# A change to a kernel

A Trainium2 kernel in raw Bass. Each change is traced through the code before it is run; then its result is given, and at the end why.

## The inputs

From the reference program:

~~~python
kernel_name = 'mk_gnn_ffn_d2_gnn_r8_9b8a14'
~~~

The reference program's inputs, by name, type and shape:

~~~text
x: float32 [1250, 512]
src: int32 [40000]
dst: int32 [40000]
L0_gnn_Ws_self: float32 [3, 512, 512]
L0_gnn_Ws_neigh: float32 [3, 512, 512]
L0_gnn_bs: float32 [3, 512]
L0_ffn_gate_w: float32 [16, 512]
L0_ffn_expert_bias: float32 [16]
L0_ffn_shared_gate_up: float32 [1024, 512]
L0_ffn_shared_down: float32 [512, 512]
L0_ffn_expert_gate_up: float32 [16, 1024, 512]
L0_ffn_expert_down: float32 [16, 512, 512]
L1_gnn_norm1_g: float32 [512]
L1_gnn_norm1_b: float32 [512]
L1_gnn_norm2_g: float32 [512]
L1_gnn_norm2_b: float32 [512]
L1_gnn_W_conv: float32 [512, 512]
L1_gnn_b_conv: float32 [512]
L1_gnn_Wq: float32 [512, 512]
L1_gnn_Wk: float32 [512, 512]
L1_gnn_Wv: float32 [512, 512]
L1_gnn_Wo: float32 [512, 512]
L1_gnn_proj: float32 [256, 64]
L1_ffn_input_patterns: float32 [256, 512]
L1_ffn_process_input_weights: float32 [1024, 256]
L1_ffn_process_values: float32 [1024, 256]
L1_ffn_output_input_weights: float32 [256, 256]
L1_ffn_output_patterns: float32 [256, 512]
~~~

## The kernel

This version passes the check below. Parts that the changes do not touch are left out, as marked.

~~~python
from contextlib import ExitStack
import concourse.bass as bass
import concourse.mybir as mybir
F32 = mybir.dt.float32
F32R = mybir.dt.float32r
BF16 = mybir.dt.bfloat16
FP16 = mybir.dt.float16
I32 = mybir.dt.int32
U32 = mybir.dt.uint32
ALU = mybir.AluOpType
ACT = mybir.ActivationFunctionType
AX = mybir.AxisListType
N_TOK, D = 1250, 512
TP = 125
NT = N_TOK // TP
KD = D // 128
# ... lines 17 to 55 left out
    def up(self):
        self.n += 1
        return 1
def build(nc, a):
    with ExitStack() as ctx:
        def sb(name, shape, dt=F32):
            return ctx.enter_context(nc.sbuf_tensor("sb_" + name, shape, dt))[:]
        def sem(name):
            return ctx.enter_context(nc.semaphore(name))
# ... lines 65 to 68 left out
        x_res = sb("x_res", [TP, NT, D])
# ... lines 70 to 73 left out
        htok, htok_r = sb_twice("htok", [TP, NT, D])
        htok_flat = htok.rearrange("p t n -> p (t n)")
        hT_conv, hT_conv_r = sb_twice("hT_conv", [128, KD * N_TOK + KD * D])
        hT = hT_conv[:, 0:KD * N_TOK].rearrange("p (k n) -> p k n", k=KD)
        w_conv = hT_conv[:, KD * N_TOK:].rearrange("p (k n) -> p k n", k=KD)
        z_reg, z_reg_r = sb_twice("z_reg", [128, NT * D])
        w_reg, w_reg_r = sb_twice("w_reg", [128, 2, 6 * 1024])
        w_conv_flat = w_conv.rearrange("p k n -> p (k n)")
        blk = sb("blk", [128, 3584])
        ident = sb("ident", [128, 128])
# ... lines 84 to 91 left out
        z_last = sb("z_last", [TP, D], F32R)
# ... lines 93 to 110 left out
        before = sb("before", [TP, TP], BF16)
# ... lines 112 to 119 left out
        psum = ctx.enter_context(nc.psum_tensor("psum", [128, 8, 512], F32))
        rows_dram = nc.dram_tensor("rows", [N_TOK, D], F32).ap()
        list_dram = nc.dram_tensor("slot_tokens", [N_SLOTS, 1], I32).ap()
        outs_dram = nc.dram_tensor("slot_outs", [N_SLOTS, D], F32).ap()
# ... lines 124 to 130 left out
        dst_f, neg_lo, key0, key, gap = (blk[0:TP, 1536 + n * ECH:1536 + (n + 1) * ECH] for n in range(5))
        sq_lo = [blk[0:TP, 3136 + n * 188:3136 + (n + 1) * 188].bitcast(BF16)[:, 0:3 * TP].rearrange(
# ... lines 133 to 146 left out
        TAIL = D - KD * TP
        self_tail = w_conv_flat[0:TP, 1928:1928 + NT * TAIL].rearrange("p (t n) -> p t n", t=NT)
        deg_row = blk[0:1, 1536:1536 + N_TOK]
        above = [v[0:TP].bitcast(BF16)[:, 0:N_TOK] for v in (w_conv_flat[:, 0:625], blk[:, 2800:3425])]
        w_flat = w_reg.rearrange("p s n -> p (s n)")
        w_gnn = w_flat.rearrange("p (m k n) -> p m k n", m=6, k=KD)
        bias_rows = blk[0:TP, 0:N_GNN * D].rearrange("p (l d) -> p l d", d=D)
        self_sum = blk[0:TP, 1536:2560].rearrange("p (l d) -> p l d", d=D)
        node_row = blk[0:TP, 2560:3584].rearrange("p (r d) -> p r d", d=D)
        normed = w_reg[0:TP, 1, 0:4 * D].rearrange("p (r n) -> p r n", r=4)
        HALF_T = NT // 2
        z_hi_rows = [z_reg_r[0:TP, i * D:(i + 1) * D] for i in range(NT)]
        z_lo_rows = [htok_r[:, i, :] for i in range(NT)]
        count_ring = [hT_conv_r[0:TP, KD * N_TOK + n * HALF_T * TP:KD * N_TOK + (n + 1) * HALF_T * TP] for n in range(3)]
        rt = blk[0:TP, 16:16 + 2400]
        zero_list = blk[:, 2600:2600 + N_SLOTS // 128].bitcast(I32)
        zero_rows = blk[:, 2660:3172]
# ... lines 164 to 197 left out
        tab_i = blk[0:1, 3230:3230 + TAB].bitcast(I32)
        shared_steps = [(o, w, f) for o, w in TOK_CHUNKS for f in range(KD)]
        xg = blk[:, 0:512]
        xgT = blk[:, 512:1024].rearrange("p (k n) -> p k n", k=KD)
        hid = blk[:, 1024:1536]
        hidT = blk[:, 1536:2048].rearrange("p (k n) -> p k n", k=KD)
        silg = blk[:, 2048:2560].rearrange("p (h n) -> p h n", h=2)
        y_blk = blk[:, 2560:3072]
        idx_all = blk[:, 3072:3072 + UNITS - PER_BLOCK + 1].bitcast(I32)
        idx = blk[:, 3228:3229].bitcast(I32)
        LAST_SLOT = 2
        a_slots = (1, 0)
        def expert_slot(slot):
            return w_reg[:, slot, :] if slot < LAST_SLOT else hT_conv[:, 0:6 * 1024]
        def expert_views(slot):
            w = expert_slot(slot)
            return (w[:, 0:W_UP].rearrange("p (k n) -> p k n", k=KD),
                    w[:, W_UP:].rearrange("p (k n) -> p k n", k=KD))
# ... lines 216 to 223 stand in the diff
        ones_w = blk[:, 3076:3201]
        half = blk[:, 3202:3204]
        s3 = blk[:, 3204:3584]
        qk = [w_reg[:, 0, 2048 + n * 1024:3072 + n * 1024].rearrange("p (f n) -> p f n", f=KD) for n in range(2)]
        qf = w_reg[:, 0, 4096:5120].rearrange("p (r t m) -> p r t m", r=2, t=2)
        kf = w_reg[:, 0, 5120:6144].rearrange("p (r t m) -> p r t m", r=2, t=2)
        qfT = w_reg[:, 1, 1040:1552].rearrange("p (m n) -> p m n", m=2)
        conv_lo_rows = [w_reg_r[0:TP, 1, 1552 + i * D:1552 + (i + 1) * D] for i in range(NT - 2)] + [
            sil_r.rearrange("p h n -> p (h n)")[0:TP, 0:D], z_last]
        conv_ring = [hT_conv_r[0:TP, n * HALF_T * TP:(n + 1) * HALF_T * TP] for n in range(4)]
        v_ext = w_reg[:, 1, 0:1040].rearrange("p (t h d) -> p t h d", t=2, h=HEADS)
        attnT = w_reg[:, 0, 4096:6096].rearrange("p (k n) -> p k n", k=KD)
        sq = [w_reg[:, 1, 2576 + n * 1024:3600 + n * 1024].rearrange("p (f n) -> p f n", f=KD) for n in range(2)]
        h_attn = w_reg[0:TP, 0, 2048:4096].rearrange("p (t d) -> p t d", d=D)
        diag = s3[:, 0:32].rearrange("p (q t h) -> p q t h", q=2, t=2)
        k_max = s3[:, 32:40]
        k_max8, k_diag = s3[0:HEADS, 40:41], s3[0:HEADS, 41:49]
        ones8 = s3[0:HEADS, 49:177]
        k_bias = s3[:, 180:196].rearrange("p (t h) -> p t h", t=2)
        q_max = s3[:, 196:212].rearrange("p (t h) -> p t h", t=2)
        q_bias = s3[:, 212:228].rearrange("p (t h) -> p t h", t=2)
        rden = s3[:, 228:244].rearrange("p (t h) -> p t h", t=2)
        bst = s3[:, 250:322].rearrange("p (k c s) -> p k c s", k=KD, c=3)
        bmv = s3[:, 322:330].rearrange("p (k s) -> p k s", k=KD)
# ... lines 248 to 256 stand in the diff
        inv_root_m = M_FEAT ** -0.5
        w_pv = w_conv_flat.rearrange("p (k n) -> p k n", n=D_PV)
        w_oi_flat = z_reg[:, 2500:3012]
        w_oi_r = w_oi_flat.rearrange("p (k n) -> p k n", k=2)
        w_pi = w_reg[:, 0, 2048:4096].rearrange("p (k n) -> p k n", k=2)
        w_ip = w_reg[:, 0, 4096:5120].rearrange("p (k n) -> p k n", k=KD)
        w_op = w_reg[:, 0, 5120:6144].rearrange("p (k n) -> p k n", k=2)
        actsT = z_reg[:, 0:2 * N_TOK].rearrange("p (k n) -> p k n", k=2)
# ... lines 265 to 274 left out
        ch = blk[0:TP, 0:400]
# ... lines 276 to 281 left out
        bad_i = blk[0:1, 400:400 + NT].bitcast(I32)
        ones_col = blk[0:TP, 420:421]
        top_s = blk[0:TP, 424:432]
        ld_edges, ld_x, ld_w0, ld_w1, ld_router = (sem("ld_" + n) for n in ("edges", "x", "w0", "w1", "router"))
        ld_shared_up, ld_shared_down = (sem("ld_shared_" + n) for n in ("up", "down"))
        ld_up = [sem(f"ld_slot{n}_up") for n in range(3)]
        ld_down = [sem(f"ld_slot{n}_down") for n in range(3)]
        ld_wconv, ld_qkv, ld_wo, ld_proj, ld_norms, ld_last, ld_values = (
            sem("ld_" + n) for n in ("wconv", "qkv", "wo", "proj", "norms", "last", "values"))
        rows_stored = [sem(f"rows_stored{n}") for n in range(4)]
        list_zeroed, outs_filled, list_scattered = (sem(n) for n in ("list_zeroed", "outs_filled", "list_scattered"))
        ld_take = [sem(f"ld_take{r}") for r in range(NT)]
        out_stored = sem("out_stored")
        v_own, g_own = (sem(n) for n in ("vector_own", "pool_own"))
        edge_pool, edge_vec, dst_turned, runs_spread = (
            sem(n) for n in ("edge_pool", "edge_vec", "dst_turned", "runs_spread"))
        IDENT, IOTAS, WIN_IOTA, TURNS, A_ZERO = 2, 4, 5, 7, 8
        CONSTS, DST_F, NEG_LO, KEY0, REACH, KEY = 5, 6, 7, 8, 11, 13
        lo_squared, lo_ready, hot_ready, adj_mm, adj_added = (
            sem(n) for n in ("lo_squared", "lo_ready", "hot_ready", "adj_mm", "adj_added"))
        adj_whole, above_seen, flag_mm, flag_ready = (
            sem(n) for n in ("adj_whole", "above_seen", "flag_mm", "flag_ready"))
        deg_mm, deg_in, deg_turned, self_in, bias_added = (
            sem(n) for n in ("deg_mm", "deg_in", "deg_turned", "self_in", "bias_added"))
        ln_moments, ln_std, ln_out = (sem(n) for n in ("ln_moments", "ln_std", "ln_out"))
        turned, hT_in = sem("turned"), sem("hT_in")
        z_mm, z_hi, z_lo = (sem(n) for n in ("z_mm", "z_hi", "z_lo"))
        counts_in, half_mm = (sem(n) for n in ("counts_in", "half_mm"))
        self_mm, neigh_mm, self_added, node_sum, x_gnn = (
            sem(n) for n in ("self_mm", "neigh_mm", "self_added", "node_sum", "x_gnn"))
        route_pool, route_pe, route_act, route_vec = (sem("route_" + n) for n in ("pool", "pe", "act", "vec"))
# ... lines 313 to 316 left out
        gate_mm, up_mm, sil_ready, hid_s_ready, down_mm, x_shared = (
            sem(n) for n in ("gate_mm", "up_mm", "sil_ready", "hid_s_ready", "down_mm", "x_shared"))
        s_pass, s_idx, s_col, s_row, s_out = (
            sem(n) for n in ("gather_may_go", "idx_in", "idx_column", "rows_in", "block_out"))
        s_xt, s_xe, s_gu, s_sil, s_hid, s_ht, s_he, s_dn, s_y = (sem(n) for n in (
            "x_turned", "x_copied", "gate_up", "silu", "hidden", "hid_turned", "hid_copied", "down", "block_y"))
        slot_free, stored, experts_over, take_added = (
            sem(n) for n in ("slot_free", "blocks_stored", "experts_over", "take_added"))
        qkv_mm, qk_in, v_in, sq_ready = (sem(n) for n in ("qkv_mm", "qk_in", "v_in", "sq_ready"))
        prep_pe, prep_vec, bn_var, bn_std, xn_ready = (
            sem(n) for n in ("prep_pe", "prep_vec", "bn_var", "bn_std", "xn_ready"))
        XN_COEF = KD + 1
        DIAG_MM, KM_MM, KMAX_TURNED, K_BIAS_MM = 1, 9, 10, 11
        MEAN_W, HALF, V_ONES, DIAG, KM_READ, K_MAX8, K_DIAG, K_BIAS = 1, 4, 5, 6, 14, 15, 17, 19
        head_pe, head_vec, head_act = (sem("head_" + n) for n in ("pe", "vec", "act"))
# ... lines 332 to 341 stand in the diff
        thr_guess, thr_refined, thr_final, counted_a, counted_b, counted_c = (
            sem(n) for n in ("thr_guess", "thr_refined", "thr_final", "counted_a", "counted_b", "counted_c"))
        neg_ready, bad_ready, bad_mm, bad_in, exp_ready = (
            sem(n) for n in ("neg_ready", "bad_ready", "bad_mm", "bad_in", "exp_ready"))
        weighed, w_inv_ready, w_turned, wT_in, agg_mm, agg_in = (
            sem(n) for n in ("weighed", "w_inv_ready", "w_turned", "wT_in", "agg_mm", "agg_in"))
# ... lines 348 to 356 stand in the diff
                ins = e.matmul(out, l, r, start=(n == 0), stop=(n == len(pairs) - 1))
            return ins
        def tile(i):
            return slice(i * TP, (i + 1) * TP)
        def vec_moments(e, n, i):
            e.bn_stats(stats[:, i, :], x_res[:, i, :]).then_inc(v_own, v.up())
            e.wait_ge(v_own, v.n)
            e.bn_aggr(mv[:, i, :], stats[:, i, :]).then_inc(ln_moments, 1)
# ... lines 365 to 371 left out
        def vec_normed(e, n, i, out):
            e.wait_ge(v_own, rstd_step[i])
            e.tensor_scalar(out, x_res[:, i, :], mv[:, i, 0:1], rstd[:, i:i + 1],
                            ALU.subtract, ALU.mult).then_inc(ln_out, 1)
        def pe_turn(e, src, b):
            for k in range(KD):
                ins = e.transpose(psum[:, b, k * TP:(k + 1) * TP], src[:, k * 128:(k + 1) * 128], ident[0:TP, 0:TP])
            ins.then_inc(turned, 1)
        def act_turned(e, i, b, func=None):
            view = psum[:, b, 0:KD * TP].rearrange("p (k n) -> p k n", k=KD)
            if func is None:
                e.copy(hT[:, :, tile(i)], view).then_inc(hT_in, 1)
            else:
                e.activation(hT[:, :, tile(i)], view, func).then_inc(hT_in, 1)
# ... lines 386 to 396 left out
        def of_tiles(t, s, first=0, last=NT):
            return [first + t - s] if 0 <= t - s < last - first else []
        v, g_ = Count(), Count()
# ... lines 400 to 439 left out
        def sync(e):
            e.dma_start(src_i, a["src"]).then_inc(ld_edges, 16)
            e.dma_start(dst_i, a["dst"]).then_inc(ld_edges, 16)
            e.dma_start(x_res[0:112], x_dram[0:112]).then_inc(ld_x, 16)
            e.dma_start(x_res[112:TP], x_dram[112:TP]).then_inc(ld_x, 16)
            e.dma_start(blk[0:TP, 0:N_GNN * D], a["L0_gnn_bs"].partition_broadcast(TP)).then_inc(ld_w0, 16)
            e.dma_start(w_flat[:, 0:2 * KD * D], a["w_gnn"][:, 0:2 * KD * D]).then_inc(ld_w0, 16)
            e.dma_start(w_flat[:, 2 * KD * D:], a["w_gnn"][:, 2 * KD * D:]).then_inc(ld_w1, 16)
            e.dma_start(gate_w.rearrange("p k n -> p (k n)"), a["L0_ffn_gate_w"]).then_inc(ld_router, 16)
            e.dma_start(bias16, a["L0_ffn_expert_bias"].partition_broadcast(TP)).then_inc(ld_router, 16)
            e.wait_ge(z_lo, 3 * NT)
            e.dma_start(w_reg[:, 0, 0:W_UP], a["w_shared"][:, 0:W_UP]).then_inc(ld_shared_up, 16)
            e.dma_start(w_reg[:, 0, W_UP:], a["w_shared"][:, W_UP:]).then_inc(ld_shared_down, 16)
            for i in range(NT):
                e.wait_ge(ln_out, NT + i + 1)
# ... lines 455 to 479 left out
            e.dma_start(w_reg[:, 1, :], a["w_qkv"]).then_inc(ld_qkv, 16)
            e.wait_ge(experts_over, 1)
            e.wait_ge(stored, 1)
            for h in range(2):
                e.dma_start(projT[h * 64:h * 64 + 64, :], a["projT"]).then_inc(ld_proj, 16)
            e.dma_start(n1[:, 0, :], a["L1_gnn_norm1_g"]).then_inc(ld_proj, 16)
            e.dma_start(n1[:, 1, :], a["L1_gnn_norm1_b"]).then_inc(ld_proj, 16)
            e.wait_ge(take_added, TOP_K * NT)
# ... lines 488 to 495 stand in the diff
            e.dma_start(w_conv_flat, a["w_values"]).then_inc(ld_values, 16)
            e.wait_ge(neigh_mm, 4 * NT)
            e.dma_start(w_oi_flat, a["w_oi"]).then_inc(ld_values, 16)
            for i in range(NT):
                e.wait_ge(x_last, i + 1)
                e.dma_start(o_dram[i], x_res[:, i, :]).then_inc(out_stored, 16)
            e.wait_ge(out_stored, 16 * NT)
# ... lines 503 to 521 left out
        def gpsimd(e):
            e.memset(ident, 0.0).then_inc(edge_pool, 1)
            e.wait_ge(edge_pool, 1)
            e.affine_select(out=ident, in_=ident, compare_op=ALU.not_equal, fill=1.0, base=0, pattern=[[-1, 128]],
# ... lines 526 to 562 left out
            e.memset(xg, 0.0).then_inc(g_own, g_.up())
            turns, end = turns_of(e)
            e.wait_ge(g_own, g_.n)
# ... lines 566 to 574 left out
                pool_rest(e, rest_a, g + whole, unit + whole * PER_BLOCK)
            with e.Fori(turns, end) as turn:
                pool_rest(e, rest_of(e, T_B, turn), block_at(e, turn), first_of(e, T_B, turn))
            total = block_at(e, end)
            e.wait_ge(s_xt, total + 1)
            e.sem_inc(s_pass, 1)
            pool_gather(e, total, DUMMY, UNIT)
            e.wait_ge(stored, 1)
# ... lines 583 to 596 stand in the diff
                   allow_small_or_imprecise_dtypes=True).then_inc(chosen_pool, 1)
            for i in range(NT):
                e.wait_ge(thr_final, i + 1)
                if i >= 2:
                    e.wait_ge(counted_c, i - 1)
                    e.wait_ge(bad_ready, i - 1)
                e.tensor_scalar(below[:, i % 2, :], acts[:, i, :], thr[:, i:i + 1], None, ALU.is_lt).then_inc(chosen_pool, 1)
                e.wait_ge(chosen_pool, BELOW + 2 * i)
                e.tensor_tensor(rest[:, i % 2, :], below[:, i % 2, :], acts[:, i, :], ALU.mult).then_inc(chosen_pool, 1)
        def act_z_hi(e, l, i, b):
            e.wait_ge(z_mm, l * NT + i + 1)
            e.copy(z_hi_rows[i], psum[0:TP, b, :]).then_inc(z_hi, 1)
        def act_counts(e, l, i):
            for h in range(2):
# ... lines 611 to 616 left out
                e.copy(counts_at(l, n), adj[:, h * HALF_T:(h + 1) * HALF_T, tile(i)]).then_inc(counts_in, 1)
        def act_self(e, i):
            e.wait_ge(self_mm, i + 1)
            e.copy(self_view(i), psum[0:TP, 5, 0:KD * TP].rearrange("p (k n) -> p k n", k=KD)).then_inc(self_in, 1)
            e.copy(self_tail[:, i, :], psum[0:TP, 5, KD * TP:D]).then_inc(self_in, 1)
# ... lines 622 to 627 left out
        def act_copy_rows(e, g):
            e.wait_ge(s_xt, g + 2)
            e.copy(xgT.rearrange("p k n -> p (k n)"), psum[:, 0, :]).then_inc(s_xe, 1)
        def act_block(e, g, unit):
# ... lines 632 to 637 left out
            e.copy(y_blk, psum[:, 5, :]).then_inc(s_y, 1)
            e.wait_ge(s_y, g + 2)
            e.dma_start(outs_dram[bass.ds(unit_of(e, unit) * UNIT, SLOTS), :], y_blk).then_inc(s_out, 16)
        def act_unit(e, g, unit):
# ... lines 642 to 646 left out
            e.copy(y_blk[:, 0:128], psum[:, 5, 0:128]).then_inc(s_y, 1)
# ... lines 648 to 653 left out
        def act_signs(e, i, t, done):
            e.activation(junk[:, 0 if t >= NT else 1, :], acts[:, i, :], ACT.Sign, bias=thr[:, i:i + 1], scale=-1.0,
# ... lines 656 to 661 left out
        def act_bad(e, i):
            e.wait_ge(bad_mm, i + 1)
            e.copy(bad_i[:, i:i + 1], psum[0:1, 0, 0:1]).then_inc(bad_in, 1)
# ... lines 665 to 669 left out
        def act_projected(e, n):
            if n < 4:
                e.wait_ge(qkv_mm, n + 1)
                e.mul(qk[n // 2][:, 2 * (n % 2):2 * (n % 2) + 2, :].rearrange("p f n -> p (f n)"),
                      psum[:, n, :], scale).then_inc(qk_in, 1)
            else:
                e.wait_ge(qkv_mm, 6)
                e.copy(v_ext[:, n - 4, :, 0:DH],
# ... lines 678 to 693 left out
        def act_head_products(e, h):
# ... lines 695 to 697 left out
            e.copy(qfT.rearrange("p m n -> p (m n)"), psum[:, 5, :]).then_inc(head_act, 1)
        def scalar(e):
            e.wait_ge(edge_vec, NEG_LO)
            e.wait_ge(edge_pool, IOTAS)
            for t in range(STEPS):
                if t < STATIC_RUNS:
                    if t >= 2:
                        e.wait_ge(lo_ready, t - 1)
                    for j in range(3):
                        c = RUN * t + j
                        e.activation(sq_lo[t % 2][:, j, :], neg_iota, ACT.Square, bias=neg_lo[:, c:c + 1],
                                     scale=-1.0).then_inc(lo_squared, 1)
                if 1 <= t <= STATIC_RUNS:
# ... lines 711 to 714 left out
                    e.activation(hot_lo[r % 2][:, 0:3, :], sq_lo[r % 2], ACT.Relu, bias=1.0,
                                 scale=-1.0).then_inc(lo_ready, 1)
# ... lines 717 to 734 left out
            for n, (o, w) in enumerate(TOK_CHUNKS):
                e.wait_ge(deg_mm, 1)
                e.copy(deg_row[:, o:o + w], psum[0:1, n, 0:w]).then_inc(deg_in, 1)
# ... lines 738 to 758 left out
            e.dma_start(outs_dram[FILL_FROM:, :].rearrange("(b p) d -> p b d", p=SLOTS),
                        zero_rows.unsqueeze(1).to_broadcast([128, (N_SLOTS - FILL_FROM) // SLOTS, D])).then_inc(outs_filled, 16)
            e.wait_ge(x_gnn, NT)
            for c, (o, w) in enumerate(TOK_CHUNKS):
                e.wait_ge(route_pe, c + 1)
                e.copy(logits_t[:, o:o + w], psum[0:N_EXP, c % 2, 0:w]).then_inc(route_act, 1)
# ... lines 765 to 803 left out
            for k in range(2, KD):
                e.activation(hT[:, k, :], hT[:, k, :], ACT.Identity, bias=bsh[:, k:k + 1],
                             scale=bsc[:, k:k + 1]).then_inc(xn_ready, 1)
# ... lines 807 to 823 left out
            for i in range(4):
                e.wait_ge(ha_mm, i + 1)
                e.copy(h_attn[:, i, :], psum[0:TP, 2 + i, :]).then_inc(ha_in, 1)
            act_counts(e, 3, NT - 1)
            for i in range(NT):
                e.wait_ge(centered, i + 1)
                if i >= LEAD:
                    e.wait_ge(sq_summed, i - LEAD + 1)
# ... lines 832 to 843 stand in the diff
                for i in of_tiles(t, 3):
                    e.wait_ge(ln_coef, i + 1)
                    e.activation(htok[:, i, :], x_res[:, i, :], ACT.Identity, bias=norm_shift[:, i:i + 1],
                                 scale=rstd[:, i:i + 1]).then_inc(ln_out, 1)
                for i in of_tiles(t, 4):
                    e.wait_ge(turned, 5 * NT + i + 1)
                    act_turned(e, i, i % 6)
            for n in range(6):
# ... lines 852 to 854 left out
            e.wait_ge(x_two, NT + 1)
# ... lines 856 to 879 left out
            for t in range(EARLY, NT + 5):
                for i in of_tiles(t, 3):
                    if i >= 2:
                        e.wait_ge(agg_mm, i - 1)
                    for g in range(2):
                        e.wait_ge(w_turned, 2 * i + g + 1)
                        e.copy(wT[:, i % 2, 4 * g:4 * g + 4, :],
                               psum[:, 1 + g, 0:4 * TP].rearrange("p (k n) -> p k n", k=4)).then_inc(wT_in, 1)
                for i in of_tiles(t, 4):
# ... lines 889 to 891 left out
                    e.copy(aggT[:, i % 2], psum[:, 4, 0:2 * TP].rearrange("p (k n) -> p k n", k=2)).then_inc(aggT_in, 1)
# ... lines 893 to 900 left out
                for i in of_tiles(t, 3):
# ... lines 902 to 905 left out
                    e.activation(agg[:, i % 2, :], psum[0:TP, 3, 0:D_PV], ACT.Copy,
                                 scale=w_inv[:, i:i + 1]).then_inc(agg_in, 1)
# ... lines 908 to 913 left out
        def vec_z(e, l, i, b, lo_rows):
            e.wait_ge(z_hi, l * NT + i + 1)
            e.tensor_tensor(lo_rows[i], psum[0:TP, b, :], z_hi_rows[i].bitcast(F32), ALU.subtract).then_inc(z_lo, 1)
# ... lines 917 to 947 left out
        def vec_turn_values(e):
# ... lines 949 to 953 left out
            e.scalar_tensor_tensor(kinds[:, 1, :], n_unit_f[0:1], 1.0, kinds[:, 0, :], ALU.is_ge,
                                   ALU.subtract).then_inc(v_own, v.up())
# ... lines 956 to 973 left out
        def vec_table(e):
# ... lines 975 to 1004 left out
            e.tensor_tensor(tab_f[:, T_BLOCK:T_BLOCK + N_TURNS], blocks_to, blocks_in, ALU.subtract).then_inc(v_own, v.up())
# ... lines 1006 to 1023 left out
        def vec_taken(e, i):
            for k in range(TOP_K):
                if k == 1 and i >= 1:
                    vec_rstd(e, 2, i - 1)
                    vec_normed(e, 2, i - 1, htok[:, i - 1, :])
# ... lines 1029 to 1032 left out
                e.scalar_tensor_tensor(x_res[:, i, :], ring[:, r, :], gating[:, i, k:k + 1], x_res[:, i, :],
                                       ALU.mult, ALU.add).then_inc(take_added, 1)
        def vec_token_stats(e, c):
            first, last = STAT_TILES[c]
            e.wait_ge(hT_in, 4 * NT + last)
            for k in range(KD):
                e.bn_stats(bst[:, k, c, :], hT[:, k, first * TP:last * TP]).then_inc(v_own, v.up())
        def vec_head_features(e, h):
# ... lines 1041 to 1047 left out
            e.scalar_tensor_tensor(q_bias[:, :, h], diag[:, 0, :, h], -1.0, q_max[:, :, h], ALU.mult,
                                   ALU.subtract).then_inc(head_vec, 1)
# ... lines 1050 to 1066 left out
        def vec_convolved(e, i):
            e.wait_ge(neigh_mm, 3 * NT + i + 1)
            total = psum[0:TP, 6 + i % 2, :]
            e.scalar_tensor_tensor(total, total, inv_deg[:, i:i + 1], b_conv, ALU.mult,
                                   ALU.add).then_inc(v_own, v.up())
            e.wait_ge(v_own, v.n)
            e.scalar_tensor_tensor(htok[:, i, :], total, 0.0, htok[:, i, :], ALU.max, ALU.add).then_inc(conv_added, 1)
# ... lines 1074 to 1134 left out
        def vec_keys(e):
            e.tensor_scalar(base, first_dst, float(N_TOK - WIN), None, ALU.min).then_inc(v_own, v.up())
            e.tensor_tensor(by_run(gap), by_run(dst_f), first_dst.unsqueeze(2).to_broadcast([TP, RUNS, RUN]),
                            ALU.subtract).then_inc(v_own, v.up())
            e.wait_ge(v_own, v.n)
            e.tensor_tensor(by_run(key), by_run(key0), base.unsqueeze(2).to_broadcast([TP, RUNS, RUN]),
                            ALU.subtract).then_inc(v_own, v.up())
# ... lines 1142 to 1144 left out
        def vector(e):
# ... lines 1146 to 1158 left out
            e.scalar_tensor_tensor(neg_lo, tile_i, float(TP), src_i, ALU.mult, ALU.subtract).then_inc(edge_vec, 1)
# ... lines 1160 to 1166 left out
            for q in range(2):
                e.tensor_scalar(reach_spread[:, q * RUNS:(q + 1) * RUNS], ident[0:RUNS, 0:RUNS], reach[:, q:q + 1],
# ... lines 1169 to 1172 left out
            e.tensor_tensor(run_span, psum[0:TP, 1, RUNS:2 * RUNS], first_dst, ALU.subtract).then_inc(v_own, v.up())
# ... lines 1174 to 1185 left out
            for t in range(STATIC_RUNS + 2):
# ... lines 1187 to 1210 left out
                for i in every(t, FIRST_LN + 3, 2):
                    if i >= 3:
                        e.wait_ge(turned, i - 2)
                    vec_normed(e, 0, i, htok[:, 7 + i % 3, :])
# ... lines 1215 to 1217 left out
            with e.Fori(0, turns) as turn:
                first = e.value_load(turn_i[0:1, bass.ds(turn_of(e, turn), 1)], min_val=0, max_val=STATIC_RUNS)
                with e.Fori(first, RUNS) as run:
# ... lines 1221 to 1227 left out
                    e.tensor_scalar(win_key[:, 0, :], dst_f[:, cols], win_at[:, 0:1], None, ALU.subtract)
                    e.drain()
                    e.tensor_copy(base_i[:, RUNS:], win_at[0:1, 1:2])
                    e.tensor_scalar(win_key[:, 1, :], key0[:, cols], win_at[:, 1:2], None, ALU.subtract)
# ... lines 1232 to 1270 left out
            for l in range(N_GNN):
# ... lines 1272 to 1280 left out
                else:
                    for t in range(NT + 3):
# ... lines 1283 to 1292 left out
                        for i in of_tiles(t, 0):
                            vec_node_sum(e, l, i)
                            e.wait_ge(node_sum, l * NT + i + 1)
                            e.tensor_tensor(x_res[:, i, :], x_res[:, i, :], node_row[:, i % 2, :], ALU.add).then_inc(x_gnn, 1)
# ... lines 1297 to 1355 left out
            e.tensor_tensor(base_f, base_f, n_unit_f, ALU.subtract).then_inc(v_own, v.up())
# ... lines 1357 to 1383 left out
            for i in range(NT):
                e.wait_ge(down_mm, i + 1)
                e.tensor_tensor(x_res[:, i, :], x_res[:, i, :], psum[0:TP, 2 + i % 6, :], ALU.add).then_inc(x_shared, 1)
# ... lines 1387 to 1399 left out
            for i in range(NT):
# ... lines 1401 to 1403 left out
                if i == DENSE_TILES:
                    e.wait_ge(stored, 1)
                    e.wait_ge(experts_over, 1)
                    e.memset(ones_w, 1.0).then_inc(prep_vec, 1)
# ... lines 1408 to 1414 left out
            vec_normed(e, 2, NT - 1, htok[:, NT - 1, :])
# ... lines 1416 to 1432 left out
            e.tensor_tensor(bsh, n1[:, 1, :], bsh, ALU.subtract).then_inc(bn_var, 1)
# ... lines 1434 to 1445 left out
            e.tensor_scalar(k_diag, ident[0:HEADS, 0:HEADS], k_max8, None, ALU.mult).then_inc(prep_vec, 1)
# ... lines 1447 to 1449 left out
            for s in range(2):
                e.scalar_tensor_tensor(k_bias[:, s, :], diag[:, 1, s, :], -1.0, psum[:, 5, 0:HEADS], ALU.mult,
                                       ALU.subtract).then_inc(prep_vec, 1)
            vec_z(e, 3, 3, 7, conv_lo_rows)
            e.wait_ge(ld_norms, 3 * 16)
# ... lines 1455 to 1464 left out
            for s in range(2):
                e.wait_ge(at_turned, s + 1)
                e.tensor_copy(attnT[:, :, s * 128:(s + 1) * 128],
                              psum[:, s, :].rearrange("p (k n) -> p k n", k=KD)).then_inc(attnT_in, 1)
            e.wait_ge(attnT_in, 2)
            e.tensor_copy(attnT[:, :, N_DENSE:4 * TP],
                          attnT[:, :, N_DENSE - 1:N_DENSE].to_broadcast([128, KD, 4 * TP - N_DENSE])).then_inc(attnT_in, 1)
            vec_convolved(e, SUMS_IN_TURNS)
            for i in range(LEAD):
                e.wait_ge(conv_added, i + 1)
                e.wait_ge(ha_in, min(i, DENSE_TILES) + 1)
                e.tensor_tensor(htok[:, i, :], htok[:, i, :], h_attn[:, min(i, DENSE_TILES), :],
                                ALU.add).then_inc(y_ready, 1)
            vec_convolved(e, SUMS_IN_TURNS + 1)
            e.wait_ge(bn2_pe, LEAD_MEAN)
            off, rest_h = psum[0:TP, 0, :], h_attn[:, DENSE_TILES, :]
            e.wait_ge(y_ready, LEAD)
            e.scalar_tensor_tensor(rest_h, off, -1.0 / (LEAD * TP), rest_h, ALU.mult, ALU.add).then_inc(v_own, v.up())
            for i in range(NT):
                if i > SUMS_IN_TURNS + 1:
                    vec_convolved(e, i)
                if i < LEAD:
                    e.scalar_tensor_tensor(htok[:, i, :], off, -1.0 / (LEAD * TP), htok[:, i, :], ALU.mult,
                                           ALU.add).then_inc(centered, 1)
                else:
                    e.wait_ge(conv_added, i + 1)
                    e.wait_ge(v_own, v.n)
                    e.tensor_tensor(htok[:, i, :], htok[:, i, :], rest_h, ALU.add).then_inc(centered, 1)
            e.wait_ge(bn2_pe, SUMS_A)
            e.tensor_scalar(sums_a, psum[:, 1, 0:2 * KD], 1.0 / N_TOK, None, ALU.mult).then_inc(v_own, v.up())
            e.wait_ge(v_own, v.n)
            e.wait_ge(bn2_pe, SUMS_B)
# ... lines 1497 to 1518 stand in the diff
                    e.wait_ge(v_own, rstd_step[i])
                    e.scalar_tensor_tensor(norm_shift[:, i:i + 1], mv[:, i, 0:1], -1.0, rstd[:, i:i + 1], ALU.mult,
                                           ALU.mult).then_inc(ln_coef, 1)
                for i in of_tiles(t, 1):
                    e.wait_ge(x_two, i + 1)
                    vec_moments(e, 3, i)
                for i in of_tiles(t, 0):
                    if i % 2 == 0:
                        e.tensor_tensor(htok[:, i, :], htok[:, i, :], sc2, ALU.mult).then_inc(v_own, v.up())
# ... lines 1528 to 1535 stand in the diff
                    e.wait_ge(counted_b, i + 1)
                    vec_refine(e, i, thr_final)
                for i in of_tiles(t, 2):
                    e.wait_ge(counted_a, i + 1)
                    vec_refine(e, i, thr_refined)
                for i in of_tiles(t, 1):
                    vec_guess(e, i)
# ... lines 1543 to 1549 left out
            for t in range(EARLY, NT + 5):
                for i in of_tiles(t, 5):
                    e.wait_ge(pat_mm, i + 1)
                    e.tensor_tensor(x_res[:, i, :], x_res[:, i, :], psum[0:TP, 6 + i % 2, :], ALU.add).then_inc(x_last, 1)
# ... lines 1554 to 1561 left out
        def pe_first_product(e, n):
# ... lines 1563 to 1567 left out
            if n % 8 == 0:
                e.wait_ge(hT_in, i + 1)
# ... lines 1570 to 1609 left out
        def pe_turn_rows(e, g):
            e.wait_ge(s_row, g * 16 + 16)
            for k in range(KD):
                ins = e.transpose(psum[:, 0, k * 128:(k + 1) * 128], xg[:, k * 128:(k + 1) * 128], ident)
            ins.then_inc(s_xt, 1)
        def pe_turn_hidden(e, g, h):
# ... lines 1616 to 1618 left out
            for k in range(2):
                ins = e.transpose(psum[:, 3 + h, k * 128:(k + 1) * 128],
                                  hid[:, h * HF + k * 128:h * HF + (k + 1) * 128], ident)
# ... lines 1622 to 1645 left out
        def pe_unit(e, slot, landing, g):
# ... lines 1647 to 1660 left out
            e.transpose(psum[:, 3, 0:128], hid[:, 0:128], ident).then_inc(s_ht, 2)
# ... lines 1662 to 1672 left out
        def pe_slot_free(e):
            e.matmul(psum[0:1, 6, 0:2], ident[:, 0:1], ident[:, 0:2], start=True, stop=True).then_inc(slot_free, 1)
        def pe_turn_normed(e, i):
            e.wait_ge(ln_out, 2 * NT + i + 1)
            if i >= 2:
                e.wait_ge(hT_in, 4 * NT + i - 1)
            pe_turn(e, htok[:, i, :], 6 + i % 2)
        def pe_conv_z(e, i):
            e.wait_ge(xn_ready, KD)
            if i >= 2:
                e.wait_ge(z_lo, 3 * NT + i - 1)
            pe_z(e, 3, i, w_conv, 6 + i % 2)
        def pe_conv_sum(e, flag, i):
            e.wait_ge(z_lo, 4 * NT)
# ... lines 1687 to 1694 stand in the diff
                ins = e.matmul(psum[:, b, s * 256:(s + 1) * 256], qk[n][rows, h // 2, s * 128:(s + 1) * 128],
                               projT[rows, :], start=True, stop=True)
            return ins
        def pe_head_features(e, h):
            if h >= 2:
                e.wait_ge(head_act, PER_HEAD_ACT * (h - 2) + QF_EXP)
            pe_features(e, 1, h, 2 * (h % 2)).then_inc(head_pe, 1)
            pe_features(e, 0, h, 2 * (h % 2) + 1).then_inc(head_pe, 1)
        def pe_head_products(e, h):
# ... lines 1704 to 1713 left out
            for m in range(2):
                for s in range(2):
                    ins = e.transpose(psum[:, 5, m * 256 + s * 128:m * 256 + (s + 1) * 128],
                                      qf[:, r, s, m * 128:(m + 1) * 128], ident)
# ... lines 1718 to 1725 left out
        def tensor(e):
            e.wait_ge(edge_pool, IDENT)
            e.wait_ge(edge_vec, DST_F)
            for j in range(RUN):
                ins = e.transpose(psum[0:RUNS, 0, j * TP:(j + 1) * TP], by_run(dst_f)[:, :, j], ident[0:TP, 0:TP])
# ... lines 1731 to 1733 left out
            for t in range(STATIC_RUNS):
                for i in every(t, FIRST_LN + 4, 2):
                    e.wait_ge(ln_out, i + 1)
                    if i >= 2:
                        e.wait_ge(hT_in, i - 1)
                    pe_turn(e, htok[:, 7 + i % 3, :], 6 + i % 2)
# ... lines 1740 to 1779 left out
            for l in range(N_GNN):
                if l > 0:
                    for i in range(NT):
                        n = l * NT + i
                        e.wait_ge(hT_in, n + 1)
# ... lines 1785 to 1787 left out
                for t in range(NT + after):
                    for i in of_tiles(t, after):
                        n = (l + 1) * NT + i
                        if l == N_GNN - 1:
                            e.wait_ge(ln_out, NT + i + 1)
                        else:
                            e.wait_ge(node_sum, l * NT + i + 1)
                        e.wait_ge(hT_in, n)
                        pe_turn(e, normed[:, i % 4, :] if l == N_GNN - 1 else node_row[:, i % 2, :], 7)
# ... lines 1797 to 1815 left out
            e.wait_ge(hT_in, 4 * NT)
# ... lines 1817 to 1823 left out
            for i in range(NT):
                ins = e.transpose(psum[0:TP, 1, i * N_EXP:(i + 1) * N_EXP], logits_t[:, tile(i)],
                                  ident[0:N_EXP, 0:N_EXP])
# ... lines 1827 to 1870 left out
            e.matmul(psum[0:1, 6, 0:2], ident[:, 0:1], ident[:, 0:2], start=True, stop=True).then_inc(experts_over, 1)
            for i in range(DENSE_TILES):
                pe_turn_normed(e, i)
            e.wait_ge(hT_in, 4 * NT + DENSE_TILES)
# ... lines 1875 to 1909 left out
            e.transpose(psum[0:HEADS, 4, 0:128], k_max, ident).then_inc(prep_pe, 1)
# ... lines 1911 to 1915 left out
            e.wait_ge(hT_in, 5 * NT)
# ... lines 1917 to 1927 left out
            for s in range(2):
                for k in range(KD):
                    ins = e.transpose(psum[:, s, k * 128:(k + 1) * 128], attn[:, s, k * 128:(k + 1) * 128], ident)
                ins.then_inc(at_turned, 1)
            pe_conv_sum(e, flag, SUMS_IN_TURNS)
            e.wait_ge(attnT_in, 3)
            e.wait_ge(ld_wo, 16)
            for i in range(4):
                group(e, psum[0:TP, 2 + i, :], [(attnT[:, k, tile(i)], w_o[:, k, :]) for k in range(KD)]).then_inc(ha_mm, 1)
            pe_conv_sum(e, flag, SUMS_IN_TURNS + 1)
            for i in range(LEAD):
                e.wait_ge(y_ready, i + 1)
                ins = e.matmul(psum[0:TP, 0, :], ones_w[0:TP, :], htok[:, i, :], start=(i == 0), stop=(i == LEAD - 1))
            ins.then_inc(bn2_pe, 1)
            for i in range(SUMS_IN_TURNS + 2, NT):
                pe_conv_sum(e, flag, i)
            e.wait_ge(centered, NT - 1)
            for k in range(KD):
                group(e, psum[:, 1, k:k + 1], [(htok[:, i, k * 128:(k + 1) * 128], ones_w[0:TP, 0:1])
                                               for i in range(LEAD, NT - 1)])
            e.wait_ge(sq_summed, LEAD - 1)
            e.wait_ge(bn2_act, SQUARED - 1)
            for k in range(KD):
# ... lines 1951 to 1958 stand in the diff
                group(e, psum[:, 3, k:k + 1], [(htok[:, NT - 1, k * 128:(k + 1) * 128],
                                                                  ones_w[0:TP, 0:1])])
            e.wait_ge(bn2_act, SQUARED)
            for k in range(KD):
# ... lines 1963 to 1984 stand in the diff
                (o, w), f = TOK_CHUNKS[n // 2], n % 2
                group(e, psum[:, n, 0:w], [(w_ip[:, k, f * 128:(f + 1) * 128], hT[:, k, o:o + w])
                                           for k in range(KD)]).then_inc(ia_mm, 1)
            e.wait_ge(ia_in, 6)
            for i in range(NT):
                for h in range(2):
                    n = 2 * i + h
                    if n >= 4:
# ... lines 1993 to 1997 left out
            for t in range(EARLY, NT + 5):
                for i in of_tiles(t, 3):
                    e.wait_ge(w_inv_ready, i + 1)
                    for g in range(2):
                        if i >= 1:
                            e.wait_ge(wT_in, 2 * (i - 1) + g + 1)
                        for k in range(4):
                            c = (4 * g + k) * 128
                            ins = e.transpose(psum[:, 1 + g, k * TP:(k + 1) * TP], wexp[i % 3][:, c:c + 128],
                                              ident[0:TP, 0:TP])
                        ins.then_inc(w_turned, 1)
                for i in of_tiles(t, 4):
                    e.wait_ge(agg_in, i + 1)
                    e.wait_ge(aggT_in, i)
                    for k in range(2):
                        ins = e.transpose(psum[:, 4, k * TP:(k + 1) * TP], agg[:, i % 2, k * 128:(k + 1) * 128],
                                          ident[0:TP, 0:TP])
# ... lines 2015 to 2047 left out
def host_arrays(inputs):
# ... lines 2049 to 2057 left out
    out["w_expert"] = np.stack([np.concatenate([by_blocks(gu.T), by_blocks(dn.T)], axis=1).reshape(128, -1, 512).swapaxes(0, 1)
                                for gu, dn in zip(g["L0_ffn_expert_gate_up"], g["L0_ffn_expert_down"])])
    out["L0_ffn_gate_w"] = by_blocks(g["L0_ffn_gate_w"].T)
    out["L0_ffn_expert_bias"] = g["L0_ffn_expert_bias"]
    out["w_qkv"] = np.concatenate([by_blocks(g[n]) for n in ("L1_gnn_Wq", "L1_gnn_Wk", "L1_gnn_Wv")], axis=1)
    out["w_last"] = np.concatenate([by_blocks(w) for w in (
        g["L1_gnn_Wo"], g["L1_ffn_process_input_weights"].T, g["L1_ffn_input_patterns"].T,
        g["L1_ffn_output_patterns"])], axis=1)
# ... lines 2066 to 2074 stand in the diff
    import numpy as np
    import concourse.bacc as bacc
    from concourse.bass_utils import run_bass_kernel_spmd
    nc = bacc.Bacc("TRN2", target_bir_lowering=False, num_devices=1)
    arrays = host_arrays(inputs)
    aps = {n: nc.dram_tensor(n, list(v.shape), mybir.dt.from_np(v.dtype), kind="ExternalInput").ap()
           for n, v in arrays.items()}
    aps["out"] = nc.dram_tensor("out", [N_TOK, D], F32, kind="ExternalOutput").ap()
# ... lines 2083 to 2085 left out
~~~

## The check

Each version is built for the chip and then run in the instruction-level simulator with its race detector on. The run must end, and the outputs must be finite and agree with the reference within bounds. A version can fail by a data race, a semaphore race, a deadlock, NaN or inf, wrong values, a read of memory that it has not written, or a refusal by the build. The simulator fills memory that was never written with NaN and refuses most reads of bytes that still belong to an earlier tile. The race detector takes semaphore waits and drains, with what follows from them, as order. Queue order serves between TensorE's matmuls and transposes, except in the row-tile case below; on another engine it does not order a compute instruction's write after an earlier compute instruction's read, whatever the distance. It also counts as data races, when nothing orders them, two engines on one PSUM bank and 32-partition quadrant, reads included; two matmuls from different row tiles of one tiling mode into one bank and quadrant; and two Pool instructions in which different Q7 cores both read or both write the same 16 partitions, the cores being counted from each operand's start partition. A wait on an engine's compute instruction covers its earlier compute instructions. Most reads of SBUF or PSUM bytes last written under another tensor's name are refused, padding included.

## Change 1, to the kernel above

~~~diff
--- before.py
+++ after.py
@@ -216,8 +216,8 @@
         ring = z_reg[0:TP, :].rearrange("p (r n) -> p r n", n=D)
         w_q, w_k, w_v = (w_reg[:, 1, n * 2048:(n + 1) * 2048].rearrange("p (k n) -> p k n", k=KD) for n in range(3))
         w_o = w_reg[:, 0, 0:2048].rearrange("p (k n) -> p k n", k=KD)
-        b_conv = blk[0:TP, 0:D]
-        diag_s, diag_c = (blk[:, (1 + n) * D:(2 + n) * D] for n in range(2))
+        b_conv, beta2 = (blk[0:TP, n * D:(n + 1) * D] for n in range(2))
+        diag_mean, diag_s = w_reg[:, 1, 2064:2064 + D], blk[:, 2 * D:3 * D]
         attn = blk[:, 1536:2560].rearrange("p (t d) -> p t d", d=D)
         projT = blk[:, 2560:2816]
         kv = blk[:, 2816:3076].rearrange("p (r m d) -> p r m d", r=2, m=2)
@@ -248,9 +248,10 @@
         bsc, bsh = s3[:, 330:334], s3[:, 334:338]
         squares = [w_reg[0:TP, 1, n * D:(n + 1) * D] for n in range(3)] + [
             blk[0:TP, 1536 + n * D:1536 + (n + 1) * D] for n in range(3)]
-        n2 = s3[:, 340:348].rearrange("p (m k) -> p m k", m=2)
+        gamma2 = s3[:, 340:344]
         sums_a, sums2 = s3[:, 348:356], s3[:, 356:364]
-        factor2, shift2, std2 = s3[:, 364:368], s3[:, 32:36], s3[:, 36:40]
+        factor2, std2 = s3[:, 364:368], s3[:, 36:40]
+        mean2 = w_reg[0:TP, 1, 2576:2576 + D]
         norm_shift = s3[0:TP, 0:NT]
         sc2 = w_reg[0:TP, 1, 1552:1552 + D]
         scale = DH ** -0.25
@@ -332,10 +333,10 @@
         K_MM, Q_MM, KV_MM, QF_TURNED, ATT_MM, PER_HEAD_PE = 1, 2, 3, 4, 5, 5
         KF, Q_BIAS, QF, KV_IN, ATT, PER_HEAD_VEC = 1, 2, 3, 4, 6, 6
         KF_EXP, QF_EXP, QFT_IN, PER_HEAD_ACT = 2, 4, 5, 5
-        at_turned, attnT_in, ha_mm, ha_in, sq_summed = (
-            sem(n) for n in ("at_turned", "attnT_in", "ha_mm", "ha_in", "sq_summed"))
-        conv_added, y_ready, centered, x_mm, ln_coef, scaled_pool, x_two = (
-            sem(n) for n in ("conv_added", "y_ready", "centered", "x_mm", "ln_coef", "scaled_pool", "x_two"))
+        at_turned, attnT_in, ha_mm, ha_in, shifted = (
+            sem(n) for n in ("at_turned", "attnT_in", "ha_mm", "ha_in", "shifted"))
+        conv_added, y_ready, centered, sq_summed, ln_coef, scaled_pool, x_two = (
+            sem(n) for n in ("conv_added", "y_ready", "centered", "sq_summed", "ln_coef", "scaled_pool", "x_two"))
         bn2_pe, bn2_act, bn2_vec = (sem(n) for n in ("bn2_pe", "bn2_act", "bn2_vec"))
         ia_mm, ia_in, chosen_pool, proc_mm, acts_in = (
             sem(n) for n in ("ia_mm", "ia_in", "chosen_pool", "proc_mm", "acts_in"))
@@ -348,9 +349,9 @@
         agg_turned, aggT_in, o_mm, outT_in, pat_mm, x_last = (
             sem(n) for n in ("agg_turned", "aggT_in", "o_mm", "outT_in", "pat_mm", "x_last"))
         BELOW = 2
-        LEAD_MEAN, SUMS_A, SUMS_B, FACTOR_ROW = 1, 2, 3, 4
-        SQUARED, STD, DIAG_C, ROW_IN = NT, NT + 1, NT + 1 + KD, NT + 2 + KD
-        VAR, DIAG_S, SHIFT = 1, 1 + KD, 2 + KD
+        LEAD_MEAN, SUMS_A, SUMS_B, MEAN_ROW, FACTOR_ROW = 1, 2, 3, 4, 5
+        SQUARED, STD, MEAN_IN, FACTOR_IN = NT, NT + 1, NT + 2, NT + 3
+        DIAG_MEAN, VAR, DIAG_S = KD, KD + 1, 2 * KD + 1
         LEAD = 6
         def group(e, out, pairs):
             for n, (l, r) in enumerate(pairs):
@@ -488,8 +489,8 @@
             e.dma_start(w_conv_flat, a["L1_gnn_W_conv"]).then_inc(ld_wconv, 16)
             e.dma_start(w_reg[:, 0, 0:KD * D], a["w_last"][:, 0:KD * D]).then_inc(ld_wo, 16)
             e.dma_start(b_conv, a["L1_gnn_b_conv"].partition_broadcast(TP)).then_inc(ld_norms, 16)
-            e.dma_start(n2[:, 0, :], a["L1_gnn_norm2_g"]).then_inc(ld_norms, 16)
-            e.dma_start(n2[:, 1, :], a["L1_gnn_norm2_b"]).then_inc(ld_norms, 16)
+            e.dma_start(beta2, a["L1_gnn_norm2_b"].partition_broadcast(TP)).then_inc(ld_norms, 16)
+            e.dma_start(gamma2, a["L1_gnn_norm2_g"]).then_inc(ld_norms, 16)
             e.wait_ge(centered, NT)
             e.dma_start(w_reg[:, 0, KD * D:], a["w_last"][:, KD * D:]).then_inc(ld_last, 16)
             e.wait_ge(z_mm, 4 * NT)
@@ -583,14 +584,21 @@
             e.wait_ge(down_mm, NT)
             for i in range(NT):
                 pool_take(e, i)
+            e.wait_ge(ld_norms, 3 * 16)
+            for i in range(NT):
+                e.wait_ge(ln_out, 2 * NT + i + 1)
+                e.tensor_tensor(x_res[:, i, :], x_res[:, i, :], beta2, ALU.add).then_inc(shifted, 1)
             for i in range(1, LEAD):
                 e.wait_ge(bn2_act, i + 1)
                 if i >= 2:
                     e.wait_ge(sq_summed, i - 1)
                 e.tensor_tensor(squares[0], squares[0], squares[i], ALU.add).then_inc(sq_summed, 1)
-            e.wait_ge(bn2_act, ROW_IN)
+            e.wait_ge(bn2_act, MEAN_IN)
             for i in range(1, NT, 2):
                 e.wait_ge(centered, i + 1)
+                e.tensor_tensor(htok[:, i, :], htok[:, i, :], mean2, ALU.subtract).then_inc(g_own, g_.up())
+                e.wait_ge(g_own, g_.n)
+                e.wait_ge(bn2_act, FACTOR_IN)
                 e.tensor_tensor(htok[:, i, :], htok[:, i, :], sc2, ALU.mult).then_inc(scaled_pool, 1)
             e.wait_ge(x_two, NT)
             e.iota(iota16, [[1, 16]], base=0, channel_multiplier=0,
@@ -832,12 +840,10 @@
                 e.square(squares[i if i < LEAD else i - LEAD + 1], htok[:, i, :]).then_inc(bn2_act, 1)
             e.wait_ge(bn2_vec, VAR)
             e.activation(std2, sums2[:, KD:], ACT.Sqrt, bias=eps).then_inc(bn2_act, 1)
-            e.wait_ge(bn2_vec, SHIFT)
-            for k in range(KD):
-                e.activation(diag_c[:, k * 128:(k + 1) * 128], ident, ACT.Copy,
-                             scale=shift2[:, k:k + 1]).then_inc(bn2_act, 1)
+            e.wait_ge(bn2_pe, MEAN_ROW)
+            e.copy(mean2, psum[0:TP, 2, :]).then_inc(bn2_act, 1)
             e.wait_ge(bn2_pe, FACTOR_ROW)
-            e.copy(sc2, psum[0:TP, 2, :]).then_inc(bn2_act, 1)
+            e.copy(sc2, psum[0:TP, 4, :]).then_inc(bn2_act, 1)
             for t in range(NT + 5):
                 for i in of_tiles(t, 2):
                     act_std(e, 3, i)
@@ -1497,22 +1503,25 @@
             e.scalar_tensor_tensor(sums2, psum[:, 3, 0:2 * KD], 1.0 / N_TOK, sums_a, ALU.mult,
                                    ALU.add).then_inc(v_own, v.up())
             e.wait_ge(v_own, v.n)
+            for k in range(KD):
+                e.tensor_scalar(diag_mean[:, k * 128:(k + 1) * 128], ident, sums2[:, k:k + 1], None,
+                                ALU.mult).then_inc(bn2_vec, 1)
             e.tensor_tensor(sums_a[:, 0:KD], sums2[:, 0:KD], sums2[:, 0:KD], ALU.mult).then_inc(v_own, v.up())
             e.wait_ge(v_own, v.n)
             e.tensor_tensor(sums2[:, KD:], sums2[:, KD:], sums_a[:, 0:KD], ALU.subtract).then_inc(bn2_vec, 1)
             e.wait_ge(bn2_act, STD)
             e.reciprocal(std2, std2).then_inc(v_own, v.up())
             e.wait_ge(v_own, v.n)
-            e.wait_ge(ld_norms, 3 * 16)
-            e.tensor_tensor(factor2, std2, n2[:, 0, :], ALU.mult).then_inc(v_own, v.up())
+            e.tensor_tensor(factor2, std2, gamma2, ALU.mult).then_inc(v_own, v.up())
             e.wait_ge(v_own, v.n)
             for k in range(KD):
                 e.tensor_scalar(diag_s[:, k * 128:(k + 1) * 128], ident, factor2[:, k:k + 1], None,
                                 ALU.mult).then_inc(bn2_vec, 1)
-            e.tensor_tensor(shift2, sums2[:, 0:KD], factor2, ALU.mult).then_inc(v_own, v.up())
-            e.wait_ge(v_own, v.n)
-            e.tensor_tensor(shift2, n2[:, 1, :], shift2, ALU.subtract).then_inc(bn2_vec, 1)
-            e.wait_ge(bn2_act, ROW_IN)
+            e.wait_ge(bn2_pe, MEAN_ROW)
+            for i in range(0, NT, 2):
+                e.tensor_tensor(htok[:, i, :], htok[:, i, :], psum[0:TP, 2, :], ALU.subtract).then_inc(v_own, v.up())
+            e.wait_ge(v_own, v.n)
+            e.wait_ge(bn2_act, FACTOR_IN)
             for t in range(NT + 3):
                 for i in of_tiles(t, 2):
                     vec_rstd(e, 3, i)
@@ -1528,8 +1537,8 @@
                         e.wait_ge(v_own, v.n)
                     else:
                         e.wait_ge(scaled_pool, i // 2 + 1)
-                    e.wait_ge(x_mm, i + 1)
-                    e.tensor_tensor(x_res[:, i, :], htok[:, i, :], psum[0:TP, 6 + i % 2, :], ALU.add).then_inc(x_two, 1)
+                    e.wait_ge(shifted, i + 1)
+                    e.tensor_tensor(x_res[:, i, :], x_res[:, i, :], htok[:, i, :], ALU.add).then_inc(x_two, 1)
             e.memset(ones_col, 1.0).then_inc(x_two, 1)
             for t in range(NT + 3):
                 for i in of_tiles(t, 3):
@@ -1687,8 +1696,6 @@
             if i >= 2:
                 e.wait_ge(conv_added, i - 1)
             pe_neighbours(e, flag, 3, i, 6 + i % 2, conv_lo_rows)
-        def pe_residual(e, i):
-            e.matmul(psum[0:TP, 6 + i % 2, :], ident[0:TP, 0:TP], x_res[:, i, :], start=True, stop=False)
         def pe_features(e, n, h, b):
             rows = slice(64 * (h % 2), 64 * (h % 2) + 64)
             for s in range(2):
@@ -1951,8 +1958,6 @@
                 ins = group(e, psum[:, 1, KD + k:KD + k + 1], [(squares[n][:, k * 128:(k + 1) * 128], ones_w[0:TP, 0:1])
                                                                for n in range(NT - LEAD)])
             ins.then_inc(bn2_pe, 1)
-            e.wait_ge(conv_added, NT - 1)
-            pe_residual(e, 0)
             e.wait_ge(centered, NT)
             e.wait_ge(ha_in, 4)
             for k in range(KD):
@@ -1963,22 +1968,15 @@
                 ins = group(e, psum[:, 3, KD + k:KD + k + 1], [(squares[NT - LEAD][:, k * 128:(k + 1) * 128],
                                                                         ones_w[0:TP, 0:1])])
             ins.then_inc(bn2_pe, 1)
-            e.wait_ge(conv_added, NT)
-            pe_residual(e, 1)
+            e.wait_ge(bn2_vec, DIAG_MEAN)
+            e.matmul(psum[0:TP, 2, :], ones_w, diag_mean, start=True, stop=True).then_inc(bn2_pe, 1)
             e.wait_ge(bn2_vec, DIAG_S)
-            e.matmul(psum[0:TP, 2, :], ones_w, diag_s, start=True, stop=True).then_inc(bn2_pe, 1)
-            e.wait_ge(bn2_act, DIAG_C)
-            for t in range(NT + 3):
-                for i in of_tiles(t, 0):
-                    if i >= 2:
-                        e.wait_ge(x_two, i - 1)
-                        pe_residual(e, i)
-                    e.matmul(psum[0:TP, 6 + i % 2, :], ones_w, diag_c, start=False, stop=True).then_inc(x_mm, 1)
-                for i in of_tiles(t, 3):
-                    e.wait_ge(ln_out, 3 * NT + i + 1)
-                    if i >= 6:
-                        e.wait_ge(hT_in, 5 * NT + i - 5)
-                    pe_turn(e, htok[:, i, :], i % 6)
+            e.matmul(psum[0:TP, 4, :], ones_w, diag_s, start=True, stop=True).then_inc(bn2_pe, 1)
+            for i in range(NT):
+                e.wait_ge(ln_out, 3 * NT + i + 1)
+                if i >= 6:
+                    e.wait_ge(hT_in, 5 * NT + i - 5)
+                pe_turn(e, htok[:, i, :], i % 6)
             e.wait_ge(hT_in, 6 * NT)
             e.wait_ge(ld_last, 16)
             for n in range(6):
@@ -2066,9 +2064,10 @@
     out["w_values"] = by_blocks(g["L1_ffn_process_values"])
     out["w_oi"] = by_blocks(g["L1_ffn_output_input_weights"].T)
     out["projT"] = np.ascontiguousarray(g["L1_gnn_proj"].T)
-    for n in ("L1_gnn_norm1_g", "L1_gnn_norm1_b", "L1_gnn_norm2_g", "L1_gnn_norm2_b"):
+    for n in ("L1_gnn_norm1_g", "L1_gnn_norm1_b", "L1_gnn_norm2_g"):
         out[n] = np.ascontiguousarray(g[n].reshape(KD, 128).T)
-    out["L1_gnn_b_conv"] = g["L1_gnn_b_conv"]
+    for n in ("L1_gnn_b_conv", "L1_gnn_norm2_b"):
+        out[n] = g[n]
     out["L1_gnn_W_conv"] = by_blocks(g["L1_gnn_W_conv"])
     return out
 def kernel(**inputs):
~~~

### Trace

1. Hunks in order.
- 216: `beta2` = `blk[0:TP, 512:1024]`, `diag_mean` = `w_reg[:,1,2064:2576]`, `diag_s` stays `blk[:,1024:1536]`, `diag_c` goes.
- 248: `gamma2` = `s3[:,340:344]`, `mean2` = `w_reg[0:TP,1,2576:3088]`, `shift2` goes.
- 332, 348: `shifted` replaces `x_mm`; `bn2_*` counts are renumbered.
- 488: `beta2` and `gamma2` loads, still three on `ld_norms`.
- 583: Pool adds `beta2` into `x_res`, and subtracts `mean2` from odd `htok` tiles.
- 832: ACT copies bank 2 to `mean2` and bank 4 to `sc2`.
- 1497: DVE builds `diag_mean` and subtracts bank 2 from even tiles.
- 1528: the `x_res` update waits on `shifted`.
- 1687, 1951, 1963: `pe_residual` goes; two row matmuls, into banks 2 and 4; the `pe_turn` loop is plain.
- 2066: host layout of `norm2_b`.

2. Counts, with NT = 10 and KD = 4. `bn2_vec`: four `diag_mean` writes give 4 = DIAG_MEAN, the variance gives 5 = VAR, four `diag_s` writes give 9 = DIAG_S. `bn2_act`: ten squares give 10, Sqrt gives 11 = STD, the `mean2` copy gives 12 = MEAN_IN, the `sc2` copy gives 13 = FACTOR_IN. `bn2_pe`: lead mean 1, sums 2 and 3, mean row 4, factor row 5. Each semaphore keeps one incrementing engine, and all constants agree.

3. Is there a cycle? DVE issues `diag_mean` (4) and the variance (5). ACT runs Sqrt (11), then waits for `bn2_pe` ≥ 4, which PE gives after `bn2_vec` ≥ 4. DVE passes STD, writes `diag_s` (9), PE gives 5, ACT gives 13. Pool's new loop waits on `ld_norms` and on `ln_out` ≥ 21..30, and only then does its `sq_summed` adds. The `ld_norms` DMAs follow `e.wait_ge(take_added, TOP_K * NT)` and need nothing from Pool's later work. `ln_out` 21..30 come from `vec_taken` and `vec_normed(e, 2, NT - 1, ...)`, before any bn2 step. The chain has no cycle.

4. Who reads bank 2 after the mean matmul? PE: `e.matmul(psum[0:TP, 2, :], ones_w, diag_mean, start=True, stop=True).then_inc(bn2_pe, 1)` takes `bn2_pe` to 4. There are now two readers.
- ACT: `e.wait_ge(bn2_pe, MEAN_ROW)`, then `e.copy(mean2, psum[0:TP, 2, :]).then_inc(bn2_act, 1)`, count 12.
- DVE: `e.wait_ge(bn2_pe, MEAN_ROW)`, then for i = 0, 2, 4, 6, 8, `e.tensor_tensor(htok[:, i, :], htok[:, i, :], psum[0:TP, 2, :], ALU.subtract)`.

Both read bank 2, partitions 0 to 124, which is all four quadrants.

5. Does anything order ACT's copy before DVE's reads? The last DVE wait on ACT before the subtractions is `e.wait_ge(bn2_act, STD)`, value 11. It covers the Sqrt, which comes before the copy in ACT's queue. The waits that follow are on `v_own` and on `bn2_pe` ≥ 4. PE's matmul 4 follows `bn2_vec` ≥ 4, and of `bn2_act` only SQUARED = 10. The wait `e.wait_ge(bn2_act, FACTOR_IN)` would cover the copy, but it stands after the loop and after `e.wait_ge(v_own, v.n)`. The copy is therefore not ordered before DVE's reads.

6. Does anything order DVE's reads before ACT's copy? Before the copy ACT waits for `bn2_vec` ≥ VAR = 5 and `bn2_pe` ≥ 4. Both events come before the subtractions in DVE's stream, and the subtractions increment only `v_own`, which ACT does not wait on. The two engines are unordered in both directions. The Trainium skill, "PSUM — Partial Sum Buffer", states that ScalarE reading against VectorE reading on one bank and quadrant raises a collision error. The check counts such a pair as a data race, reads included. The whole stretch is printed in the diff, so no omitted line sits between these waits. This is a data race on PSUM bank 2.

7. Bank 4, now written by the factor matmul. ACT read it in the `h_attn` copy for i = 2 (`psum[0:TP, 2 + i, :]`). PE passes `e.wait_ge(ha_in, 4)` before both row matmuls, which covers banks 2 to 5. ACT reads bank 4 after FACTOR_ROW and is its only reader. No conflict arises here.

8. Later writes to banks 2 and 4. `pe_turn(e, htok[:, i, :], i % 6)` writes bank 2 at i = 2 and bank 4 at i = 4, after `ln_out` ≥ 33 and ≥ 35. Those increments are ACT's, and they come after both copies. They follow `ln_coef`, which DVE gives after the subtractions. Bank 0 at i = 0 is also behind `ln_coef`, hence behind DVE's `off` reads. PE's removed waits were `conv_added`, `x_two` and DIAG_C, and they guarded banks 6 and 7 and `diag_c`, which this section no longer uses.

9. `diag_mean`, columns 2064 to 2576 of slot 1. `squares[0..2]` end at 1536 and `sc2` is 1552 to 2064, so neither overlaps. It is `conv_lo_rows[1]` under `w_reg_r`, read by PE in the convolution sums. DVE writes it after `bn2_pe` ≥ SUMS_B, which follows the last `pe_conv_sum` on PE. All 128 partitions and 512 columns are written under `w_reg` before the matmul reads them. `sums2` is read behind `e.wait_ge(v_own, v.n)`, and the later write touches only `sums2[:, KD:]`.

10. `mean2`, columns 2576 to 3088, is `conv_lo_rows[2]` and `sq[0]`. ACT writes it after `bn2_pe` ≥ 4, which is past those PE reads. Pool reads it after MEAN_IN. Ordered.

11. `beta2`, `blk` columns 512 to 1024, was `xgT`. The sync queue passes `experts_over` and `stored` before the load. Pool reads it after `ld_norms` ≥ 48, the full count of three DMAs. `gamma2` is covered on DVE by the earlier `e.wait_ge(ld_norms, 3 * 16)` after `vec_z`, so dropping the second wait costs nothing.

12. Pool's write to `x_res[:, i, :]`. `ln_out` ≥ 21 + i is DVE's `vec_normed(e, 2, i, ...)`, which covers the earlier `take_added` write and the moments of tile i. DVE's next use waits for `shifted` ≥ i + 1. Any other readers of `x_res` in the lines left out between 1416 and 1464 are not judged. The operands are in SBUF and start at partition 0, which is legal for Pool.

13. Writes to `htok`. Pool's subtraction follows MEAN_IN = 12, which covers ACT's squares and, through `bn2_pe` ≥ 4, PE's sums. `e.wait_ge(g_own, g_.n)` separates the subtraction from the multiply. DVE's even tiles follow STD and MEAN_ROW, and each instruction has one PSUM input, which is allowed.

14. Values. Before: x + c·s + (β − mean·s). After: (x + β) + (c − mean)·s. These are the same expression, and `beta2` is a row broadcast from the unreshaped host array.

15. Weighing. The counts, the order of waits, the new SBUF regions and the arithmetic all hold. One fault remains: ACT's `mean2` copy and DVE's five subtractions read bank 2 on the same quadrants, both released by `bn2_pe` ≥ 4, with no wait between them. The missing order is the same on every schedule, so the forecast is a data race reported at the first of the two accesses to find the other unordered.

Verdict before the run: it fails with a data race (chance of passing: 4 in 100).

### Result

The version failed with a data race.

~~~text
PsumBankConflict: PSUM bank conflict (core 0): Activation READ(psum) and the earlier DVE READ(psum) both use PSUM bank 2, partitions 0-31, and nothing orders them: the earlier instruction is DVE instruction #1237 and engine Activation is only synchronized with DVE instructions through #1226.
Prior Instruction I-6258 : DVE TensorTensor out=[dt.float32@sb_htok_set+4096:[[5120, 125], [1, 512]]] in=[dt.float32@sb_htok_set+4096:[[5120, 125], [1, 512]], dt.float32@psum_set+1024:[[4096, 125], [1, 512]]] op=AluOpType.subtract  update:S[vector_own]++1
Current Instruction I-2568 : ACT TensorCopy wait:S[bn2_pe]>=4 out=[dt.float32@sb_w_reg_set+8720:[[12288, 125], [1, 512]]] in=[dt.float32@psum_set+1024:[[4096, 125], [1, 512]]]  update:S[bn2_act]++1
~~~

## Trying a fix

Steps 5 and 6 found it: DVE #1237 is a bank 2 subtraction and I-2568 is the `mean2` copy, while Activation knows DVE only through #1226. A repair must order the two readers; making DVE wait for MEAN_IN uses an existing count.

~~~diff
--- before.py
+++ after.py
@@ -1519,4 +1519,5 @@
                                 ALU.mult).then_inc(bn2_vec, 1)
             e.wait_ge(bn2_pe, MEAN_ROW)
+            e.wait_ge(bn2_act, MEAN_IN)
             for i in range(0, NT, 2):
                 e.tensor_tensor(htok[:, i, :], htok[:, i, :], psum[0:TP, 2, :], ALU.subtract).then_inc(v_own, v.up())
~~~

The `mean2` copy takes `bn2_act` to 12, so all five subtractions now follow ACT's read of bank 2. The copy needs `bn2_vec` at VAR and `bn2_pe` at MEAN_ROW, both supplied before DVE reaches the new wait, so no cycle forms. No count changes. The remaining risk is a later fault that the first one hid, likely in lines left out around `x_res` or `blk`; the printed orders there look sound. Chance of passing: 88 in 100.

The patched version passed the check.

The run confirms that the missing order between the two bank 2 readers was the only fault that the check found; nothing was run on a chip. The wait cures it: the subtractions still read PSUM, now behind the copy. Only the overlap of the two reads is given up. The `bn2_pe` wait above it is now redundant, since ACT passes that count before copying. ACT could instead wait for the subtractions, through a count of their own. That a repair must order the two readers was too strong: giving each reader its own copy of the row, in different banks, would also part them (not run).

## Why change 1 failed

The rule comes from the check and agrees with the Trainium skill, "PSUM — Partial Sum Buffer": two engines on one bank and quadrant collide, reads included. Before the change ACT's `sc2` copy was the only printed reader of the row that a matmul left in bank 2. A run on a chip is harmed if the reads overlap in time: the same page reports status 1004 and mostly wrong read data (not run on a chip).

The trace in hindsight. Steps 4 to 6 decide the case and hold. The counts of step 2 recompute as given.

One statement is false: step 1 says that `diag_s` stays `blk[:,1024:1536]`. Before the change it was `blk[:,512:1024]`; the change moves it to the columns of the removed `diag_c`, and `beta2` takes its old ones. The verdict does not rest on this.

Steps 3 and 8 rested on left-out lines for some of the earlier `vec_normed` calls, whose `ln_out` increments make up the first 30; steps 9 and 10 on `pe_neighbours`, and step 11 on the unprinted readers of `xgT`. Step 12 left any other `x_res` readers unjudged. The patched version keeps all those lines unchanged and passed, so the simulator found no race there. The trace named no second fault, and the run showed none.

To carry over. When a change lets a second engine use a PSUM bank and quadrant, be it only to read, check that waits, direct or through other engines, put one access after the other; a shared wait on the producing matmul does not order two reads of one bank and quadrant.
